# A change to a kernel

A Trainium2 kernel in raw Bass. Each change is traced through the code before it is run; then its result is given, and at the end why.

## The kernel

This version passes the check below. Parts that the changes do not touch are left out, as marked.

~~~python
import concourse.bass as bass
from concourse import mybir
from contextlib import ExitStack
F32 = mybir.dt.float32
BF16 = mybir.dt.bfloat16
F16 = mybir.dt.float16
I32 = mybir.dt.int32
U32 = mybir.dt.uint32
ALU = mybir.AluOpType
ACT = mybir.ActivationFunctionType
AX = mybir.AxisListType
ITEMS, CHANNELS, IMAGE = 64, 3, 64
# ... lines 13 to 17 left out
DIM = 256
ROWS = 1 + PATCHES + TEXT
HEADS, HEAD = 16, 16
EXPERTS, HIDDEN = 8, 512
# ... lines 22 to 24 left out
P = 128
CHUNKS = DIM // P
PER = 4
GROUPS = ITEMS // PER
SPAN = PER * ROWS
LOOP = 8
MASKED = -1e30
ROW = DIM + EXPERTS
# ... lines 33 to 40 left out
QK_SCALE, V_SCALE, P_SCALE = 32.0, 64.0, 4096.0
PAIRS = HEADS // 2
VCOLS = 2 * HEAD + 1
SIDE = HEADS - 1
TAG = 64
class Step:
    def __init__(self, b, turn=None, stride=LOOP):
        self.b, self.turn, self.stride = b, turn, stride
    def n(self, f):
        v = f(self.b)
        return v if self.turn is None else v + (f(self.b + self.stride) - v) * self.turn
FIRST_STEPS, LAST_STEP = 2 * LOOP, 4 * (GROUPS - 1) + 12
LOOP_TURNS = GROUPS // 2 - 3
def run_steps(eng, step):
# ... lines 55 to 59 left out
    for b in range(FIRST_STEPS + LOOP * LOOP_TURNS, LAST_STEP):
        step(Step(b))
def run_experts(eng, step):
    for e in range(2):
        step(Step(e))
    with eng.Fori(0, EXPERTS // 2 - 2) as turn:
        for e in range(2, 4):
            step(Step(e, turn, stride=2))
# ... lines 68 to 107 stand in the diff
    patch_rows = nc.dram_tensor("patch_rows", [ITEMS, PATCHES, DIM], F32).ap()
    stored = nc.dram_tensor("stored", [TOKENS, ROW], F32).ap()
    gate_rows = nc.dram_tensor("gate_rows", [EXPERTS, TOKENS], F32).ap()
    q_rows = nc.dram_tensor("q_rows", [2, DIM, SPAN], F16).ap()
    k_rows = nc.dram_tensor("k_rows", [2, DIM, SPAN], F16).ap()
    ctx = ExitStack()
    with ctx:
        def sb(name, shape, dt=F32):
            return ctx.enter_context(nc.sbuf_tensor(name, shape, dt))
        def sem(name):
            return ctx.enter_context(nc.semaphore(name))
        ident = sb("ident", [P, P])
# ... lines 120 to 140 left out
                return ap
        at = Carve()
        h = at(ITEMS, DIM, parts=ROWS)
        wq, wk, wv, wo = (at(CHUNKS, DIM) for _ in range(4))
        wgT = at(CHUNKS, EXPERTS)
        wg_rows = at(DIM, parts=EXPERTS)
# ... lines 147 to 152 stand in the diff
        K2 = [w.bitcast(F16).rearrange("p (a o t) -> p a o t", o=2, t=SPAN) for w in k2_words]
        working = at.at
        Q2 = [at(PAIRS, SPAN, dt=F16) for _ in range(2)]
        q_parts, k_parts = ([at(CHUNKS, SPAN, dt=F16) for _ in range(2)] for _ in range(2))
        xn = at(PER, DIM, parts=ROWS)
        xT = at(CHUNKS, SPAN)
        prob = [at(4, 4, ROWS, parts=ROWS) for _ in range(2)]
        probT = [at(4, 4, ROWS, dt=F16, parts=ROWS) for _ in range(2)]
        unnormed = at(HEADS, VCOLS, parts=ROWS)
        summed = at(HEADS, HEAD, parts=ROWS)
        attn = at(DIM, parts=ROWS)
        attn_nT = at(CHUNKS, ROWS)
        xn2 = [at(PER, ROW, parts=ROWS) for _ in range(2)]
        x2T = at(CHUNKS, SPAN)
        gate_sb = [at(SPAN, parts=EXPERTS) for _ in range(2)]
        top = at(4, 4, parts=ROWS)
        recip = at(HEADS, parts=ROWS)
# ... lines 170 to 176 left out
        pt.at = working
# ... lines 178 to 187 left out
        low, high, middle, count = (rt(1) for _ in range(4))
# ... lines 189 to 216 left out
        S = ctx.enter_context(nc.psum_tensor("S", [P, 4, 512], F32))
        R = [ctx.enter_context(nc.psum_tensor(f"R{i}", [P, 512], F32)) for i in range(2)]
        B6 = ctx.enter_context(nc.psum_tensor("B6", [P, 512], F32))
        B7 = ctx.enter_context(nc.psum_tensor("B7", [P, 512], F32))
        (s_weights, s_patchw, s_text, s_rows_in) = map(sem, ("s_weights", "s_patchw", "s_text", "s_rows_in"))
        s_images = [sem(f"s_images{i}") for i in range(2)]
        s_columns = sem("s_columns")
        s_build, s_const = sem("s_build"), sem("s_const")
        s_patch, s_patch_sb = sem("s_patch"), sem("s_patch_sb")
        s_patch_out = [sem(f"s_patch_out{i}") for i in range(2)]
        s_wgT, s_wgT_sb = sem("s_wgT"), sem("s_wgT_sb")
        s_ring = sem("s_ring")
        s_free = [sem(f"s_free{i}") for i in range(2)]
# ... lines 230 to 237 stand in the diff
        s_pow = [sem(f"s_pow{i}") for i in range(2)]
        s_rstd = [sem(f"s_rstd{i}") for i in range(2)]
        s_normed = [sem(f"s_normed{i}") for i in range(2)]
        s_bias, s_h_out = sem("s_bias"), sem("s_h_out")
        s_stored = [sem(f"s_stored{i}") for i in range(2)]
        s_gate_out = [sem(f"s_gate_out{i}") for i in range(2)]
        s_sc, s_consts2, s_build2 = map(sem, ("s_sc", "s_consts2", "s_build2"))
        s_dve, s_rowtop, s_abs, s_pe, s_count, s_total, s_expd = map(
            sem, ("s_dve", "s_rowtop", "s_abs", "s_pe", "s_count", "s_total", "s_expd"))
        s_slots, s_slotT, s_slotT_sb = map(sem, ("s_slots", "s_slotT", "s_slotT_sb"))
        s_match, s_onehot, s_list, s_number, s_index = map(
            sem, ("s_match", "s_onehot", "s_list", "s_number", "s_index"))
        s_raw = [sem(f"s_raw{i}") for i in range(2)]
        s_xg = [sem(f"s_xg{i}") for i in range(2)]
        s_ering, s_emoved = sem("s_ering"), sem("s_emoved")
        s_hidden, s_silu, s_hT = map(sem, ("s_hidden", "s_silu", "s_hT"))
        s_wexp, s_tokw, s_y, s_y_sb = map(sem, ("s_wexp", "s_tokw", "s_y", "s_y_sb"))
        s_added = [sem(f"s_added{i}") for i in range(2)]
        block = ctx.enter_context(nc.Block())
# ... lines 257 to 269 stand in the diff
            counts = [k if isinstance(k, int) else eng.to_reg(k) for k in n]
            eng.wait_ge(s_const, 1)
            return counts
        def tile_rows(t):
            return P if t < TILES - 1 else LAST
        @block.sync
        def _(sp):
            xv = x.rearrange("b c (g i) w -> b g c (i w)", g=GRID)
            for t in range(2):
                for c in range(CHANNELS):
                    sp.dma_start(images[t][:, c, :], xv[32 * t:32 * (t + 1), :, c, :]).then_inc(s_images[t], 16)
                if t == 0:
                    sp.dma_start(tokw, tok_W.rearrange("(k p) e -> p k e", p=P)).then_inc(s_patchw, 16)
# ... lines 283 to 295 left out
            for u in range(UNITS):
                t, j = divmod(u, GRID)
                sp.wait_ge(s_patch_sb, u + 1)
                sp.dma_start(by_row[P * t:P * (t + 1), j, :], patch_sb[u % 2]
                             ).then_inc(s_patch_out[u % 2], 16)
            for i in range(2):
                sp.wait_ge(s_patch_out[i], 16 * UNITS // 2)
            sp.dma_start(h[1:1 + PATCHES, :, :], patch_rows.rearrange("b n e -> n b e")).then_inc(s_rows_in, 16)
            def restack(kind, s, which, gpar, first=False):
                parts, rows = (q_parts, q_rows) if kind == "q" else (k_parts, k_rows)
                s_out, s_in, reads = (s_q_out, s_q_in, 4) if kind == "q" else (s_k_out, s_k_in, 8)
                for i in range(2):
                    wait_moved(sp, kind, s, which, i)
                if which(s.b) > 0:
                    sp.wait_ge(s_in, s.n(lambda b: 16 * reads * which(b)))
                for i in range(2):
# ... lines 312 to 318 stand in the diff
                            p0 = 64 * other + 32 * mine
                            sp.dma_start(Q2[gpar][p0:p0 + 32],
                                         rows[mine].rearrange("(a p) t -> p a t", p=32)).then_inc(s_in, 16)
                        else:
                            for o in range(2):
                                p0 = 64 * mine + 32 * other + 16 * o
                                sp.dma_start(K2[gpar][p0:p0 + 16, :, o, :],
# ... lines 326 to 333 stand in the diff
                g, k = divmod(b, PER)
                if k == 2 and 0 <= g - 1 < GROUPS:
                    rows = bass.ds(s.n(lambda b: b - 2 - PER), PER)
                    sp.wait_ge(s_res, s.n(lambda b: b - 2))
                    sp.dma_start(out.rearrange("b s c -> s b c")[:, rows, :], h[:, rows, :]).then_inc(s_h_out, 16)
                if k == 3 and 0 <= g - 2 < GROUPS:
                    par = g % 2
                    wait_moved(sp, "gate", s, lambda b: b // PER - 2)
                    sp.dma_start(gate_rows[:, bass.ds(s.n(lambda b: (b // PER - 2) * SPAN), SPAN)], gate_sb[par]
                                 ).then_inc(s_gate_out[par], 16)
                    wait_moved(sp, "gateT", s, lambda b: b // PER - 2)
                    sp.dma_start(stored.rearrange("(b s) c -> s b c", s=ROWS)[
                        :, bass.ds(s.n(lambda b: b - 3 - 2 * PER), PER), :], xn2[par]).then_inc(s_stored[par], 16)
# ... lines 347 to 355 left out
            sp.dma_start(sc, gate_rows.rearrange("e (g t) -> (e g) t", g=SEGS)).then_inc(s_sc, 16)
            def load_expert(s):
                par = s.b % 2
                if s.b >= 0:
                    sp.wait_ge(s_ering, s.n(lambda e: ering(e - 1, XG_TILES + W_TILES)))
                e = s.n(lambda e: e + 2)
                sp.dma_start(w1_raw[par], W1.rearrange("e (m p) c -> p e m c", p=P)[:, e]).then_inc(s_raw[par], 16)
                sp.dma_start(w3_raw[par], W3.rearrange("e (m p) c -> p e m c", p=P)[:, e]).then_inc(s_raw[par], 16)
                sp.dma_start(w2_raw[par], W2.rearrange("e (m p) c -> p e m c", p=P)[:, e]).then_inc(s_raw[par], 16)
            load_expert(Step(-2))
            load_expert(Step(-1))
            with sp.Fori(0, EXPERTS // 2 - 1) as turn:
                for e in range(2):
                    load_expert(Step(e, turn, stride=2))
            for i in range(2):
                sp.wait_ge(s_added[i], 16 * TILES * EXPERTS // 2)
        @block.gpsimd
        def _(pool):
# ... lines 374 to 379 stand in the diff
                      allow_small_or_imprecise_dtypes=True).then_inc(s_build, 1)
            pool.wait_ge(s_build, 1)
            pool.affine_select(out=ident[:, :], in_=ident[:, :], compare_op=ALU.not_equal, fill=1.0, base=0,
                               pattern=[[-1, P]], channel_multiplier=1)
            pool.affine_select(out=mask, in_=mask, compare_op=ALU.is_ge, fill=MASKED, base=0,
                               pattern=[[0, 4], [-1, ROWS]], channel_multiplier=1)
# ... lines 386 to 389 left out
            pool.tensor_copy(ident_b[:, :], ident[:, :]).then_inc(s_const, 1)
            def power(norm, count):
                pool.wait_ge(s_var[norm], count)
                pool.tensor_tensor(rstd[norm], spread[norm], minus_half, ALU.pow).then_inc(s_pow[norm], 1)
                pool.wait_ge(s_pow[norm], count)
                pool.tensor_tensor(shift[norm], minus_mean[norm], rstd[norm], ALU.mult).then_inc(s_rstd[norm], 1)
            def add_bias(g, count):
                pool.wait_ge(s_normed[0], count)
                rows = h[:, bass.ds(g * PER, PER), :]
                pool.tensor_tensor(rows, rows, bo_rep.unsqueeze(1).to_broadcast([ROWS, PER, DIM]), ALU.add
                                   ).then_inc(s_bias, 1)
            pool.wait_ge(s_weights, 16 * 6)
            for g in range(2):
                power(0, g + 1)
                add_bias(g, g + 1)
            def step(s):
# ... lines 406 to 415 stand in the diff
                                       recip.unsqueeze(2).to_broadcast([ROWS, HEADS, HEAD]), ALU.mult
                                       ).then_inc(s_norm, 1)
                if b % PER == 1 and b // PER + 2 < GROUPS:
                    power(0, s.n(lambda b: b // PER + 3))
                    add_bias(s.n(lambda b: b // PER + 2), s.n(lambda b: b // PER + 3))
                if b % PER == 2 and 0 <= b // PER - 1 < GROUPS:
# ... lines 422 to 482 left out
        def _(act):
            def move(dst, src, bank):
                act.activation(dst, src, ACT.Copy).then_inc(s_free[bank], 1)
            def high(dst, src, scale):
                act.activation(dst, src, ACT.Copy, scale=scale).then_inc(s_high, 1)
            for u in range(UNITS):
                if u >= 2:
                    act.wait_ge(s_patch, u - 1)
                act.wait_ge(s_ring, 2 * u + 1)
                move(patchT[u % 2][:, 0:4, :], R[0][:, :].rearrange("p (k n) -> p k n", k=4), 0)
# ... lines 493 to 526 stand in the diff
                    last = act.activation(dst[:, i, 0:DIM], h[:, g * PER + i, :], ACT.Identity,
                                          bias=shift[norm][:, i:i + 1], scale=rstd[norm][:, i:i + 1])
# ... lines 529 to 542 stand in the diff
                         .rearrange("p (j t) -> p j t", j=4), P_SCALE)
                if 1 <= b <= ITEMS:
                    if b > 1:
# ... lines 546 to 555 stand in the diff
                    act.wait_ge(s_pv, s.n(lambda b: b))
                    if b > 1:
                        act.wait_ge(s_norm, s.n(lambda b: b - 1))
# ... lines 559 to 570 stand in the diff
                if b % PER == 2 and 0 <= b // PER - 1 < GROUPS:
                    par = (b // PER - 1) % 2
# ... lines 573 to 584 stand in the diff
            def emove(i, dst, src):
                act.activation(dst, src, ACT.Copy).then_inc(s_emoved, 1)
            def weights(s, first):
                par = (s.b + 1) % 2
                for i in range(W_TILES):
                    act.wait_ge(s_ering, s.n(lambda e: ering(e, XG_TILES + i + 1)))
                    src = R[ering(s.b, XG_TILES + i) % 2]
                    if i < 4:
                        dst = (w1T if i < 2 else w3T)[par][:, i % 2, :]
# ... lines 594 to 598 left out
            def expert(s):
# ... lines 600 to 621 left out
                for t in range(TILES):
                    n = tile_rows(t)
                    act.wait_ge(s_y, s.n(lambda e: TILES * e + t + 1))
                    act.activation(y[par][0:n, t, :], (B6, B7)[t % 2][0:n, 0:DIM], ACT.Identity,
                                   scale=token_w[par][0:n, t:t + 1]).then_inc(s_y_sb, 1)
            run_experts(act, expert)
        @block.vector
        def _(dve):
# ... lines 630 to 646 left out
            def norm_stats(norm, g, count, later=True):
                for i in range(PER):
                    last = dve.bn_stats(stats[norm][:, i, :], h[:, g * PER + i, :])
                last.then_inc(s_stats[norm], 1)
                before, count = in_register(dve, [count - 1, count])
                dve.wait_ge(s_stats[norm], count)
                if later:
                    dve.wait_ge(s_normed[norm], before)
                for i in range(PER):
                    last = dve.bn_aggr(mean_var[norm][:, i, :], stats[norm][:, i, :])
                last.then_inc(s_aggr[norm], 1)
                dve.wait_ge(s_aggr[norm], count)
                dve.tensor_scalar(minus_mean[norm], mean_var[norm][:, :, 0], -1.0, None, ALU.mult)
# ... lines 660 to 726 stand in the diff
                chain[0] += 1
                ins.then_inc(s_dve, 1)
                dve.wait_ge(s_dve, chain[0])
            dve.wait_ge(s_sc, 16)
            dve.wait_ge(s_consts2, 1)
            dve.tensor_reduce(row_top, sc, AX.X, ALU.max).then_inc(s_rowtop, 1)
            dve.tensor_reduce(abs_top, sc, AX.X, ALU.max, apply_absolute_value=True).then_inc(s_rowtop, 1)
# ... lines 734 to 840 left out
        def _(pe):
            def ring_free(kind, s, which, i):
                pe.wait_ge(s_free[ring_tile(kind, which(s.b), i)[0]],
                           s.n(lambda b: ring_tile(kind, which(b), i)[1] - 1))
# ... lines 845 to 874 left out
            for c in range(CHUNKS):
                last = pe.transpose(B6[:, c * EXPERTS:(c + 1) * EXPERTS], wg_rows[:, c * P:(c + 1) * P],
                                    ident[0:EXPERTS, 0:EXPERTS])
            last.then_inc(s_wgT, 1)
            def also_moved(kind, s, which, next_bank):
# ... lines 880 to 945 stand in the diff
                    gpar, item = b // PER % 2, b % PER
# ... lines 947 to 964 stand in the diff
                    for j in range(4):
                        last = pe.transpose(dst[0:ROWS, ROWS * j:ROWS * (j + 1)],
                                            prob[(b - 1) % 2][:, r, j, :], ident[0:ROWS, 0:ROWS])
                    last.then_inc(s_ring, 1)
                def outputs(r):
                    wait_moved(pe, "probsT", s, lambda b: b - 1, r)
                    gpar, item = (b - 1) // PER % 2, (b - 1) % PER
                    for j in range(4):
                        head = 4 * r + j
                        dst = B7[0:ROWS, 0:VCOLS] if head == SIDE else \
                            B6[0:ROWS, VCOLS * head:VCOLS * (head + 1)]
                        for part in range(2):
                            last = pe.matmul(dst, probT[part][:, r, j, :], v[gpar][:, item, head, :],
                                             start=(part == 0), stop=(part == 1), skip_group_check=True)
                    if r == 3:
                        last.then_inc(s_pv, 1)
                if 1 <= b <= ITEMS:
# ... lines 982 to 1020 stand in the diff
            pe.wait_ge(s_consts2, 1)
            pe.wait_ge(s_dve, 1)
            pe.matmul(B7[:, DIM:DIM + EXPERTS], all_ones[0:1, :], top_row[0:1, :], start=True, stop=True
                      ).then_inc(s_pe, 1)
            with pe.Fori(0, BISECTIONS) as turn:
                pe.wait_ge(s_count, turn + 1)
# ... lines 1027 to 1031 left out
            pe.matmul(B7[:, DIM:DIM + EXPERTS], all_ones, own_sums, start=True, stop=True).then_inc(s_total, 1)
# ... lines 1033 to 1051 left out
            def weights(s):
                par = (s.b + 1) % 2
                pe.wait_ge(s_raw[par], s.n(lambda e: 48 * ((e + 1) // 2 + 1)))
                for i in range(W_TILES):
                    dst = ering_tile(s, XG_TILES + i)
# ... lines 1057 to 1067 left out
            def expert(s):
                par = s.b % 2
                pe.wait_ge(s_xg[par], s.n(lambda e: 16 * TILES * (e // 2 + 1)))
                for i in range(XG_TILES):
                    dst = ering_tile(s, i)
# ... lines 1073 to 1127 left out
~~~

## The check

Each version is built for the chip and then run in the instruction-level simulator with its race detector on. The run must end, and the outputs must be finite and agree with the reference within bounds. A version can fail by a data race, a semaphore race, a deadlock, NaN or inf, wrong values, a read of memory that it has not written, or a refusal by the build. The simulator fills memory that was never written with NaN and refuses most reads of bytes that still belong to an earlier tile.

## Change 1, to the kernel above

~~~diff
--- before.py
+++ after.py
@@ -68,40 +68,28 @@
     for e in range(EXPERTS - 2, EXPERTS):
         step(Step(e))
 SPLIT = ("probsT", "q", "k", "v")
+def pieces(b, lot):
+    g, k = divmod(b, PER)
+    kinds = ([("k", g + 1, lot)], [("v", g + 1, lot)],
+             [("gate", g - 2, 0)] if lot else [("xT", g + 2, 0), ("xT", g + 2, 1)],
+             [("q", g + 2, 1), ("x2T", g - 1, 0), ("x2T", g - 1, 1)] if lot else
+             [("gateT", g - 2, 0), ("q", g + 2, 0)])[k]
+    return [t for t in kinds if 0 <= t[1] < GROUPS]
 def ring_tiles(b):
-    g, k = divmod(b, PER)
-    tiles = []
-    if 1 <= b <= ITEMS:
-        tiles += [("probsT", b - 1)] * 4
-    if k == 0 and g + 1 < GROUPS:
-        tiles += [("k", g + 1)] * 2
-    if k == 1 and g + 1 < GROUPS:
-        tiles += [("v", g + 1)] * 2
-    if k == 2:
-        if g + 2 < GROUPS:
-            tiles += [("xT", g + 2)] * 2
-        if 0 <= g - 2 < GROUPS:
-            tiles += [("gate", g - 2)]
-    if k == 3:
-        if 0 <= g - 2 < GROUPS:
-            tiles += [("gateT", g - 2)]
-        if g + 2 < GROUPS:
-            tiles += [("q", g + 2)] * 2
-        if 0 <= g - 1 < GROUPS:
-            tiles += [("x2T", g - 1)] * 2
-    if 2 <= b < ITEMS + 2:
-        tiles += [("attnT", b - 2)]
-    return tiles
+    probs = [("probsT", b - 1, r) for r in range(4)] if 1 <= b <= ITEMS else []
+    attn = [("attnT", b - 2, 0)] if 2 <= b < ITEMS + 2 else []
+    return attn + probs[0:2] + pieces(b, 0) + probs[2:4] + pieces(b, 1)
 UNITS = 2 * GRID
-FIRST_PIECES = (("xT", 0), ("q", 0), ("k", 0), ("v", 0), ("xT", 1), ("q", 1))
+FIRST_PIECES = [(_kind, _g, _i) for _kind, _g in (("xT", 0), ("q", 0), ("k", 0), ("v", 0), ("xT", 1), ("q", 1))
+                for _i in range(2)]
 RING_AT = {}
 SPLIT_AT = {}
 _n, _m = 2 * UNITS, 0
-for _t in [_t for _t in FIRST_PIECES for _ in range(2)] + [_t for _b in range(LAST_STEP) for _t in ring_tiles(_b)]:
-    RING_AT.setdefault(_t, _n)
+for _t in FIRST_PIECES + [_t for _b in range(LAST_STEP) for _t in ring_tiles(_b)]:
+    RING_AT[_t] = _n
     _n += 1
     if _t[0] in SPLIT:
-        SPLIT_AT.setdefault(_t, _m)
+        SPLIT_AT[_t] = _m
         _m += 1
 def build(nc, x, txt, tok_W, tok_b, cls_token, Wq, Wk, Wv, Wo, bo, Wg, W1, W2, W3, out):
     out_rows = out.rearrange("b s c -> (b s) c")
@@ -147,6 +135,7 @@
         bo_rep = at(DIM, parts=ROWS)
         mask = at(4, ROWS, dt=BF16, parts=ROWS)
         minus_half = at(PER, parts=ROWS)
+        minus_one = at(HEADS, parts=ROWS)
         v = [at(PER, HEADS, VCOLS, dt=F16, parts=ROWS) for _ in range(2)]
         K2_WORDS = PAIRS * 2 * SPAN // 2
         k2_words = [at(K2_WORDS) for _ in range(2)]
@@ -230,8 +219,8 @@
         s_high = sem("s_high")
         s_q_out, s_q_in, s_k_out, s_k_in = map(sem, ("s_q_out", "s_q_in", "s_k_out", "s_k_in"))
         s_scores, s_max, s_sub, s_exp = map(sem, ("s_scores", "s_max", "s_sub", "s_exp"))
-        s_pv, s_unnormed, s_recip, s_summed, s_norm, s_proj, s_res = map(
-            sem, ("s_pv", "s_unnormed", "s_recip", "s_summed", "s_norm", "s_proj", "s_res"))
+        s_pv, s_unnormed, s_summed, s_norm, s_proj, s_res = map(
+            sem, ("s_pv", "s_unnormed", "s_summed", "s_norm", "s_proj", "s_res"))
         s_stats = [sem(f"s_stats{i}") for i in range(2)]
         s_aggr = [sem(f"s_aggr{i}") for i in range(2)]
         s_var = [sem(f"s_var{i}") for i in range(2)]
@@ -257,13 +246,13 @@
         XG_TILES, W_TILES = TILES // 2, 6
         EXPERT_TILES = XG_TILES + W_TILES
         def ring_tile(kind, which, i=0):
-            n = RING_AT[(kind, which)] + i
+            n = RING_AT[(kind, which, i)]
             return n % 2, n // 2 + 1
         def wait_moved(eng, kind, s, which, i=0):
             eng.wait_ge(s_free[ring_tile(kind, which(s.b), i)[0]],
                         s.n(lambda b: ring_tile(kind, which(b), i)[1]))
         def filled(kind, which, i=0):
-            return RING_AT[(kind, which)] + i + 1
+            return RING_AT[(kind, which, i)] + 1
         def ering(e, i):
             return W_TILES + e * EXPERT_TILES + i
         def in_register(eng, n):
@@ -312,7 +301,7 @@
                     sp.dma_start(rows[i].rearrange("(c p) t -> p c t", p=P), parts[i]).then_inc(s_out, 16)
                 sp.wait_ge(s_out, s.n(lambda b: 32 * (which(b) + 1)))
                 if which(s.b) >= 2:
-                    sp.wait_ge(s_scores, s.n(lambda b: PER * (which(b) - 1)))
+                    sp.wait_ge(s_scores, s.n(lambda b: 4 * PER * (which(b) - 1)))
                 for mine in range(2):
                     for other in range(2):
                         if kind == "q":
@@ -326,8 +315,8 @@
                                              rows[mine].rearrange("(a o p) t -> o p a t", o=2, p=16)[o]
                                              ).then_inc(s_in, 16)
             sp.wait_ge(s_const, 1)
-            for kind, which in FIRST_PIECES:
-                if kind in ("q", "k"):
+            for kind, which, i in FIRST_PIECES:
+                if kind in ("q", "k") and i == 1:
                     restack(kind, Step(0), lambda b: which, which % 2)
             def step(s):
                 b = s.b
@@ -374,6 +363,7 @@
             pool.memset(ident[:, :], 0.0)
             pool.memset(mask, 0.0)
             pool.memset(minus_half, -0.5)
+            pool.memset(minus_one, -1.0)
             for i in range(2):
                 pool.memset(k2_words[i], 0.0)
             pool.iota(iota_f[:, :], pattern=[[1, P]], base=0, channel_multiplier=0,
@@ -406,10 +396,9 @@
                 b = s.b
                 if 2 <= b < ITEMS + 2:
                     pool.wait_ge(s_unnormed, s.n(lambda b: b - 1))
-                    pool.tensor_tensor(summed, unnormed[:, :, 0:HEAD], unnormed[:, :, HEAD:2 * HEAD], ALU.add
-                                       ).then_inc(s_summed, 1)
+                    pool.tensor_tensor(summed, unnormed[:, :, 0:HEAD], unnormed[:, :, HEAD:2 * HEAD], ALU.add)
+                    pool.tensor_tensor(recip, unnormed[:, :, VCOLS - 1], minus_one, ALU.pow).then_inc(s_summed, 1)
                     pool.wait_ge(s_summed, s.n(lambda b: b - 1))
-                    pool.wait_ge(s_recip, s.n(lambda b: b - 1))
                     if b > 2:
                         pool.wait_ge(s_ring, s.n(lambda b: filled("attnT", b - 3)))
                     pool.tensor_tensor(attn.rearrange("p (h d) -> p h d", d=HEAD), summed,
@@ -493,34 +482,27 @@
                 act.wait_ge(s_ring, 2 * u + 2)
                 move(patchT[u % 2][:, 4:6, :], R[1][:, 0:2 * P].rearrange("p (k n) -> p k n", k=2), 1)
             act.wait_ge(s_const, 1)
-            def piece(kind, s, which, gpar):
-                def tile(i):
-                    act.wait_ge(s_ring, s.n(lambda b: filled(kind, which(b), i)))
-                    return R[ring_tile(kind, which(s.b), i)[0]]
-                def bank(i):
-                    return ring_tile(kind, which(s.b), i)[0]
+            def piece(kind, s, which, gpar, i):
+                bank = ring_tile(kind, which(s.b), i)[0]
+                if kind in ("q", "k") and i == 0 and which(s.b) > 0:
+                    act.wait_ge(s_q_out if kind == "q" else s_k_out, s.n(lambda b: 32 * which(b)))
+                if kind == "gate" and which(s.b) >= 2:
+                    act.wait_ge(s_gate_out[gpar], s.n(lambda b: 16 * (which(b) // 2)))
+                act.wait_ge(s_ring, s.n(lambda b: filled(kind, which(b), i)))
                 if kind == "xT":
-                    for i in range(2):
-                        move(xT[:, i, :], tile(i)[:, 0:SPAN], bank(i))
+                    move(xT[:, i, :], R[bank][:, 0:SPAN], bank)
                 if kind in ("q", "k"):
-                    if which(s.b) > 0:
-                        act.wait_ge(s_q_out if kind == "q" else s_k_out, s.n(lambda b: 32 * which(b)))
-                    for i in range(2):
-                        high((q_parts if kind == "q" else k_parts)[0][:, i, :], tile(i)[:, 0:SPAN], QK_SCALE)
+                    high((q_parts if kind == "q" else k_parts)[0][:, i, :], R[bank][:, 0:SPAN], QK_SCALE)
                 if kind == "v":
-                    for i in range(2):
-                        high(v[gpar][:, 2 * i:2 * i + 2, :, 0:HEAD],
-                             tile(i)[0:ROWS, :].rearrange("p (i h d) -> p i h d", i=2, d=HEAD), V_SCALE)
+                    high(v[gpar][:, 2 * i:2 * i + 2, :, 0:HEAD],
+                         R[bank][0:ROWS, :].rearrange("p (i h d) -> p i h d", i=2, d=HEAD), V_SCALE)
                 if kind == "x2T":
-                    for i in range(2):
-                        move(x2T[:, i, :], tile(i)[:, 0:SPAN], bank(i))
+                    move(x2T[:, i, :], R[bank][:, 0:SPAN], bank)
                 if kind == "gate":
-                    if which(s.b) >= 2:
-                        act.wait_ge(s_gate_out[gpar], s.n(lambda b: 16 * (which(b) // 2)))
-                    move(gate_sb[gpar], tile(0)[0:EXPERTS, 0:SPAN], bank(0))
+                    move(gate_sb[gpar], R[bank][0:EXPERTS, 0:SPAN], bank)
                 if kind == "gateT":
                     move(xn2[gpar][:, :, DIM:ROW],
-                         tile(0)[0:ROWS, 0:PER * EXPERTS].rearrange("p (i e) -> p i e", i=PER), bank(0))
+                         R[bank][0:ROWS, 0:PER * EXPERTS].rearrange("p (i e) -> p i e", i=PER), bank)
             def norm_rows(norm, g, dst, count):
                 act.wait_ge(s_rstd[norm], count)
                 for i in range(PER):
@@ -529,14 +511,23 @@
                 last.then_inc(s_normed[norm], 1)
             act.wait_ge(s_text, 16 * 9)
             act.wait_ge(s_rows_in, 16)
-            for kind, which in FIRST_PIECES:
-                if kind == "xT":
+            for kind, which, i in FIRST_PIECES:
+                if kind == "xT" and i == 0:
                     if which > 0:
                         act.wait_ge(s_ring, filled("xT", 0, 1))
                     norm_rows(0, which, xn, which + 1)
-                piece(kind, Step(0), lambda b: which, which % 2)
+                piece(kind, Step(0), lambda b: which, which % 2, i)
+            def lot(s, n):
+                for kind, which, i in pieces(s.b, n):
+                    piece(kind, s, lambda b, lag=which - s.b // PER: b // PER + lag, which % 2, i)
             def step(s):
                 b = s.b
+                if 2 <= b < ITEMS + 2:
+                    if b > 2:
+                        act.wait_ge(s_proj, s.n(lambda b: b - 2))
+                    act.wait_ge(s_ring, s.n(lambda b: filled("attnT", b - 2)))
+                    bank = ring_tile("attnT", b - 2)[0]
+                    move(attn_nT, R[bank][:, 0:2 * ROWS].rearrange("p (c t) -> p c t", c=2), bank)
                 def turned(r):
                     act.wait_ge(s_ring, s.n(lambda b: filled("probsT", b - 1, r)))
                     high(probT[0][:, r], R[ring_tile("probsT", b - 1, r)[0]][0:ROWS, 0:SPAN]
@@ -546,10 +537,7 @@
                         act.wait_ge(s_pv, s.n(lambda b: b - 1))
                     turned(0)
                     turned(1)
-                if b < ITEMS:
-                    act.wait_ge(s_sub, s.n(lambda b: b + 1))
-                    act.activation(prob[b % 2], prob[b % 2], ACT.Exp, scale=HEAD ** -0.5 / QK_SCALE ** 2
-                                   ).then_inc(s_exp, 1)
+                lot(s, 0)
                 if 1 <= b <= ITEMS:
                     turned(2)
                     turned(3)
@@ -559,12 +547,11 @@
                     act.activation(unnormed[:, 0:SIDE, :], B6[0:ROWS, 0:SIDE * VCOLS]
                                    .rearrange("p (h d) -> p h d", d=VCOLS), ACT.Copy)
                     act.activation(unnormed[:, SIDE, :], B7[0:ROWS, 0:VCOLS], ACT.Copy).then_inc(s_unnormed, 1)
-                seen = set()
-                for kind, which in ring_tiles(b):
-                    if kind not in ("probsT", "attnT") and kind not in seen:
-                        seen.add(kind)
-                        lag = which - b // PER
-                        piece(kind, s, lambda b, lag=lag: b // PER + lag, which % 2)
+                lot(s, 1)
+                if b < ITEMS:
+                    act.wait_ge(s_sub, s.n(lambda b: 4 * b + 4))
+                    act.activation(prob[b % 2], prob[b % 2], ACT.Exp, scale=HEAD ** -0.5 / QK_SCALE ** 2
+                                   ).then_inc(s_exp, 1)
                 if b % PER == 1 and b // PER + 2 < GROUPS:
                     act.wait_ge(s_ring, s.n(lambda b: filled("xT", b // PER + 1, 1)))
                     norm_rows(0, s.n(lambda b: b // PER + 2), xn, s.n(lambda b: b // PER + 3))
@@ -573,12 +560,6 @@
                     if b // PER - 1 >= 2:
                         act.wait_ge(s_stored[par], s.n(lambda b: 16 * ((b // PER - 1) // 2)))
                     norm_rows(1, s.n(lambda b: b // PER - 1), xn2[par], s.n(lambda b: b // PER))
-                if 2 <= b < ITEMS + 2:
-                    if b > 2:
-                        act.wait_ge(s_proj, s.n(lambda b: b - 2))
-                    act.wait_ge(s_ring, s.n(lambda b: filled("attnT", b - 2)))
-                    bank = ring_tile("attnT", b - 2)[0]
-                    move(attn_nT, R[bank][:, 0:2 * ROWS].rearrange("p (c t) -> p c t", c=2), bank)
             run_steps(act, step)
             act.wait_ge(s_dve, OWN_TOP)
             act.activation(work[0], sc, ACT.Exp, bias=own_top).then_inc(s_expd, 1)
@@ -660,67 +641,71 @@
                 dve.tensor_scalar(spread[norm], mean_var[norm][:, :, 1], EPS, None, ALU.add
                                   ).then_inc(s_var[norm], 1)
             def take_low(dst, tile, parts, scale, kind, s, which, i):
-                dve.wait_ge(s_high, s.n(lambda b: SPLIT_AT[(kind, which(b))] + i + 1))
+                dve.wait_ge(s_high, s.n(lambda b: SPLIT_AT[(kind, which(b), i)] + 1))
                 dve.scalar_tensor_tensor(dst, tile, scale, parts, ALU.mult, ALU.subtract
                                          ).then_inc(s_free[ring_tile(kind, which(s.b), i)[0]], 1)
-            def piece(kind, s, which, gpar):
-                for i in range(2):
-                    tile = R[ring_tile(kind, which(s.b), i)[0]]
-                    if kind in ("q", "k"):
-                        parts = q_parts if kind == "q" else k_parts
-                        take_low(parts[1][:, i, :], tile[:, 0:SPAN], parts[0][:, i, :], QK_SCALE, kind, s, which, i)
-                    if kind == "v":
-                        items = v[gpar][:, 2 * i:2 * i + 2]
-                        take_low(items[:, :, :, HEAD:2 * HEAD],
-                            tile[0:ROWS, :].rearrange("p (i h d) -> p i h d", i=2, d=HEAD),
-                            items[:, :, :, 0:HEAD], V_SCALE, kind, s, which, i)
+            def piece(kind, s, which, gpar, i):
+                tile = R[ring_tile(kind, which(s.b), i)[0]]
+                if kind in ("q", "k"):
+                    parts = q_parts if kind == "q" else k_parts
+                    take_low(parts[1][:, i, :], tile[:, 0:SPAN], parts[0][:, i, :], QK_SCALE, kind, s, which, i)
+                if kind == "v":
+                    items = v[gpar][:, 2 * i:2 * i + 2]
+                    take_low(items[:, :, :, HEAD:2 * HEAD],
+                             tile[0:ROWS, :].rearrange("p (i h d) -> p i h d", i=2, d=HEAD),
+                             items[:, :, :, 0:HEAD], V_SCALE, kind, s, which, i)
             dve.wait_ge(s_text, 16 * 9)
             dve.wait_ge(s_rows_in, 16)
             dve.wait_ge(s_const, 1)
             for g in range(2):
                 norm_stats(0, g, g + 1, later=g > 0)
-            for kind, which in FIRST_PIECES:
-                piece(kind, Step(0), lambda b: which, which % 2)
+            for kind, which, i in FIRST_PIECES:
+                piece(kind, Step(0), lambda b: which, which % 2, i)
+            def lot(s, n):
+                for kind, which, i in pieces(s.b, n):
+                    piece(kind, s, lambda b, lag=which - s.b // PER: b // PER + lag, which % 2, i)
             def step(s):
                 b = s.b
+                def scores(r):
+                    return S[0:ROWS, r, 0:SPAN].rearrange("p (j t) -> p j t", j=4)
+                def largest(r):
+                    if b < ITEMS:
+                        dve.wait_ge(s_scores, s.n(lambda b: 4 * b + r + 1))
+                        dve.tensor_reduce(top[:, r, :], scores(r), AX.X, ALU.max).then_inc(s_max, 1)
+                def turned(r):
+                    if 1 <= b <= ITEMS:
+                        take_low(probT[1][:, r], R[ring_tile("probsT", b - 1, r)[0]][0:ROWS, 0:SPAN]
+                                 .rearrange("p (j t) -> p j t", j=4), probT[0][:, r], P_SCALE,
+                                 "probsT", s, lambda b: b - 1, r)
+                largest(0)
+                turned(0)
+                largest(1)
+                turned(1)
+                if 2 <= b < ITEMS + 2:
+                    if (b - 2) % PER == 0:
+                        dve.wait_ge(s_bias, s.n(lambda b: (b - 2) // PER + 1))
+                    dve.wait_ge(s_proj, s.n(lambda b: b - 1))
+                    row = h[:, s.n(lambda b: b - 2), :]
+                    dve.tensor_tensor(row, row, B7[0:ROWS, DIM:2 * DIM], ALU.add).then_inc(s_res, 1)
+                largest(2)
+                turned(2)
+                lot(s, 0)
+                largest(3)
+                turned(3)
                 if b < ITEMS:
-                    scores = S[0:ROWS, :, 0:SPAN].rearrange("p r (j t) -> p r j t", j=4)
-                    dve.wait_ge(s_scores, s.n(lambda b: b + 1))
-                    dve.tensor_reduce(top, scores, AX.X, ALU.max).then_inc(s_max, 1)
-                    dve.wait_ge(s_max, s.n(lambda b: b + 1))
                     if b >= 2:
                         dve.wait_ge(s_ring, s.n(lambda b: filled("probsT", b - 2, 3)))
-                    dve.tensor_tensor(prob[b % 2], scores, top.unsqueeze(3).to_broadcast([ROWS, 4, 4, ROWS]),
-                                      ALU.subtract).then_inc(s_sub, 1)
-                def turned(r):
-                    take_low(probT[1][:, r], R[ring_tile("probsT", b - 1, r)[0]][0:ROWS, 0:SPAN]
-                        .rearrange("p (j t) -> p j t", j=4), probT[0][:, r], P_SCALE, "probsT", s, lambda b: b - 1, r)
-                if 1 <= b <= ITEMS:
-                    turned(0)
-                    turned(1)
-                if 2 <= b < ITEMS + 2:
-                    dve.wait_ge(s_unnormed, s.n(lambda b: b - 1))
-                    dve.reciprocal(recip, unnormed[:, :, VCOLS - 1]).then_inc(s_recip, 1)
-                if 3 <= b < ITEMS + 3:
-                    if (b - 3) % PER == 0:
-                        dve.wait_ge(s_bias, s.n(lambda b: (b - 3) // PER + 1))
-                    dve.wait_ge(s_proj, s.n(lambda b: b - 2))
-                    row = h[:, s.n(lambda b: b - 3), :]
-                    dve.tensor_tensor(row, row, B7[0:ROWS, DIM:2 * DIM], ALU.add).then_inc(s_res, 1)
+                    for r in range(4):
+                        dve.wait_ge(s_max, s.n(lambda b: 4 * b + r + 1))
+                        dve.tensor_tensor(prob[b % 2][:, r], scores(r),
+                                          top[:, r, :].unsqueeze(2).to_broadcast([ROWS, 4, ROWS]),
+                                          ALU.subtract).then_inc(s_sub, 1)
+                lot(s, 1)
                 if b % PER == 0 and b // PER + 2 < GROUPS:
                     norm_stats(0, s.n(lambda b: b // PER + 2), s.n(lambda b: b // PER + 3))
                 if b % PER == 2 and 0 <= b // PER - 1 < GROUPS:
                     dve.wait_ge(s_res, s.n(lambda b: b // PER * PER))
                     norm_stats(1, s.n(lambda b: b // PER - 1), s.n(lambda b: b // PER), later=b // PER > 1)
-                if 1 <= b <= ITEMS:
-                    turned(2)
-                    turned(3)
-                seen = set()
-                for kind, which in ring_tiles(b):
-                    if kind in ("q", "k", "v") and kind not in seen:
-                        seen.add(kind)
-                        lag = which - b // PER
-                        piece(kind, s, lambda b, lag=lag: b // PER + lag, which % 2)
             run_steps(dve, step)
             chain = [0]
             def then(ins):
@@ -880,66 +865,53 @@
                 for i in range(2 if kind != "gate" else 1):
                     if ring_tile(kind, which(s.b), i)[0] != next_bank:
                         wait_moved(pe, kind, s, which, i)
-            def piece(kind, s, which, gpar):
-                def tile(i):
+            def piece(kind, s, which, gpar, i):
+                bank = ring_tile(kind, which(s.b), i)[0]
+                dst = R[bank]
+                if kind in ("xT", "x2T"):
+                    norm, rows = (0, xn) if kind == "xT" else (1, xn2[gpar])
+                    pe.wait_ge(s_normed[norm], s.n(lambda b: which(b) + 1))
                     ring_free(kind, s, which, i)
-                    return R[ring_tile(kind, which(s.b), i)[0]]
-                if kind == "xT":
-                    pe.wait_ge(s_normed[0], s.n(lambda b: which(b) + 1))
-                    for i in range(2):
-                        dst = tile(i)
-                        for j in range(PER):
-                            last = pe.transpose(dst[:, ROWS * j:ROWS * (j + 1)], xn[:, j, P * i:P * (i + 1)],
-                                                ident[0:ROWS, 0:ROWS])
-                        last.then_inc(s_ring, 1)
+                    for j in range(PER):
+                        last = pe.transpose(dst[:, ROWS * j:ROWS * (j + 1)], rows[:, j, P * i:P * (i + 1)],
+                                            ident[0:ROWS, 0:ROWS])
                 if kind in ("q", "k"):
                     w = wq if kind == "q" else wk
-                    also_moved("xT", s, which, ring_tile(kind, which(s.b))[0])
-                    for i in range(2):
-                        dst = tile(i)
+                    also_moved("xT", s, which, bank)
+                    ring_free(kind, s, which, i)
+                    for k in range(CHUNKS):
+                        last = pe.matmul(dst[:, 0:SPAN], w[:, k, P * i:P * (i + 1)], xT[:, k, :],
+                                         start=(k == 0), stop=(k == CHUNKS - 1))
+                if kind == "v":
+                    ring_free(kind, s, which, i)
+                    for j in range(2):
                         for k in range(CHUNKS):
-                            last = pe.matmul(dst[:, 0:SPAN], w[:, k, P * i:P * (i + 1)], xT[:, k, :],
+                            last = pe.matmul(dst[0:ROWS, DIM * j:DIM * (j + 1)],
+                                             xT[:, k, ROWS * (2 * i + j):ROWS * (2 * i + j + 1)], wv[:, k, :],
                                              start=(k == 0), stop=(k == CHUNKS - 1))
-                        last.then_inc(s_ring, 1)
-                if kind == "v":
-                    for i in range(2):
-                        dst = tile(i)
-                        for j in range(2):
-                            for k in range(CHUNKS):
-                                last = pe.matmul(dst[0:ROWS, DIM * j:DIM * (j + 1)],
-                                                 xT[:, k, ROWS * (2 * i + j):ROWS * (2 * i + j + 1)], wv[:, k, :],
-                                                 start=(k == 0), stop=(k == CHUNKS - 1))
-                        last.then_inc(s_ring, 1)
-                if kind == "x2T":
-                    pe.wait_ge(s_normed[1], s.n(lambda b: which(b) + 1))
-                    for i in range(2):
-                        dst = tile(i)
-                        for j in range(PER):
-                            last = pe.transpose(dst[:, ROWS * j:ROWS * (j + 1)],
-                                                xn2[gpar][:, j, P * i:P * (i + 1)], ident[0:ROWS, 0:ROWS])
-                        last.then_inc(s_ring, 1)
                 if kind == "gate":
-                    also_moved("x2T", s, which, ring_tile("gate", which(s.b))[0])
-                    dst = tile(0)
+                    also_moved("x2T", s, which, bank)
+                    ring_free(kind, s, which, i)
                     for k in range(CHUNKS):
                         last = pe.matmul(dst[0:EXPERTS, 0:SPAN], wgT[:, k, :], x2T[:, k, :],
                                          start=(k == 0), stop=(k == CHUNKS - 1))
-                    last.then_inc(s_ring, 1)
                 if kind == "gateT":
-                    bank = ring_tile("gateT", which(s.b))[0]
-                    assert s.turn is None or ring_tile("gate", which(s.b))[0] == bank
-                    free, = in_register(pe, [s.n(lambda b: ring_tile("gateT", which(b))[1] - 1)])
+                    router, free = in_register(pe, [s.n(lambda b: ring_tile("gate", which(b))[1]),
+                                                    s.n(lambda b: ring_tile("gateT", which(b))[1] - 1)])
+                    if ring_tile("gate", which(s.b))[0] != bank:
+                        pe.wait_ge(s_free[1 - bank], router)
                     pe.wait_ge(s_free[bank], free)
-                    also_moved("gate", s, which, bank)
-                    dst = R[bank]
                     for j in range(PER):
                         last = pe.transpose(dst[0:ROWS, EXPERTS * j:EXPERTS * (j + 1)],
                                             gate_sb[gpar][:, ROWS * j:ROWS * (j + 1)],
                                             ident[0:EXPERTS, 0:EXPERTS])
-                    last.then_inc(s_ring, 1)
-            for kind, which in FIRST_PIECES:
-                piece(kind, Step(0), lambda b: which, which % 2)
+                last.then_inc(s_ring, 1)
+            for kind, which, i in FIRST_PIECES:
+                piece(kind, Step(0), lambda b: which, which % 2, i)
             pe.wait_ge(s_wgT_sb, 1)
+            def lot(s, n, tiles=slice(None)):
+                for kind, which, i in pieces(s.b, n)[tiles]:
+                    piece(kind, s, lambda b, lag=which - s.b // PER: b // PER + lag, which % 2, i)
             def step(s):
                 b = s.b
                 if b < ITEMS:
@@ -947,18 +919,26 @@
                     if item == 0:
                         pe.wait_ge(s_q_in, s.n(lambda b: 16 * 4 * (b // PER + 1)))
                         pe.wait_ge(s_k_in, s.n(lambda b: 16 * 8 * (b // PER + 1)))
-                    if b > 0:
-                        pe.wait_ge(s_sub, s.n(lambda b: b))
                     for r in range(4):
+                        if b > 0:
+                            pe.wait_ge(s_sub, s.n(lambda b: 4 * b - 3 + r))
                         pe.matmul(S[0:ROWS, r, 0:SPAN], ident_b[0:ROWS, 0:ROWS],
                                   mask.rearrange("p j t -> p (j t)"), start=True, stop=False,
                                   skip_group_check=True)
-                    for a in range(PAIRS):
-                        last = pe.matmul(S[0:ROWS, a // 2, 2 * ROWS * (a % 2):2 * ROWS * (a % 2 + 1)],
-                                         Q2[gpar][:, a, ROWS * item:ROWS * (item + 1)],
-                                         K2[gpar][:, a, :, ROWS * item:ROWS * (item + 1)],
-                                         start=False, stop=(a % 2 == 1), skip_group_check=True)
-                    last.then_inc(s_scores, 1)
+                        for a in (2 * r, 2 * r + 1):
+                            last = pe.matmul(S[0:ROWS, r, 2 * ROWS * (a % 2):2 * ROWS * (a % 2 + 1)],
+                                             Q2[gpar][:, a, ROWS * item:ROWS * (item + 1)],
+                                             K2[gpar][:, a, :, ROWS * item:ROWS * (item + 1)],
+                                             start=False, stop=(a % 2 == 1), skip_group_check=True)
+                        last.then_inc(s_scores, 1)
+                if 2 <= b < ITEMS + 2:
+                    pe.wait_ge(s_norm, s.n(lambda b: b - 1))
+                    ring_free("attnT", s, lambda b: b - 2, 0)
+                    dst = R[ring_tile("attnT", b - 2)[0]]
+                    for c in range(CHUNKS):
+                        last = pe.transpose(dst[:, ROWS * c:ROWS * (c + 1)], attn[:, P * c:P * (c + 1)],
+                                            ident[0:ROWS, 0:ROWS])
+                    last.then_inc(s_ring, 1)
                 def turn(r):
                     ring_free("probsT", s, lambda b: b - 1, r)
                     dst = R[ring_tile("probsT", b - 1, r)[0]]
@@ -982,39 +962,28 @@
                     pe.wait_ge(s_exp, s.n(lambda b: b))
                     turn(0)
                     turn(1)
-                    if b > 1:
-                        pe.wait_ge(s_unnormed, s.n(lambda b: b - 1))
+                if 2 <= b < ITEMS + 2:
+                    wait_moved(pe, "attnT", s, lambda b: b - 2)
+                    pe.wait_ge(s_unnormed, s.n(lambda b: b - 1))
+                    if b > 2:
+                        pe.wait_ge(s_res, s.n(lambda b: b - 2))
+                    for c in range(CHUNKS):
+                        last = pe.matmul(B7[0:ROWS, DIM:2 * DIM], attn_nT[:, c, :], wo[:, c, :],
+                                         start=(c == 0), stop=(c == CHUNKS - 1))
+                    last.then_inc(s_proj, 1)
+                lot(s, 0)
+                if 1 <= b <= ITEMS:
                     outputs(0)
                     turn(2)
                     outputs(1)
                     turn(3)
                     outputs(2)
-                    if b > 2:
-                        pe.wait_ge(s_res, s.n(lambda b: b - 2))
+                lot(s, 1, slice(0, 1))
+                if 1 <= b <= ITEMS:
+                    if b > 1:
+                        pe.wait_ge(s_res, s.n(lambda b: b - 1))
                     outputs(3)
-                seen = set()
-                for kind, which in ring_tiles(b):
-                    if kind not in ("probsT", "attnT") and kind not in seen:
-                        seen.add(kind)
-                        lag = which - b // PER
-                        piece(kind, s, lambda b, lag=lag: b // PER + lag, which % 2)
-                if 2 <= b < ITEMS + 2:
-                    pe.wait_ge(s_norm, s.n(lambda b: b - 1))
-                    ring_free("attnT", s, lambda b: b - 2, 0)
-                    dst = R[ring_tile("attnT", b - 2)[0]]
-                    for c in range(CHUNKS):
-                        last = pe.transpose(dst[:, ROWS * c:ROWS * (c + 1)], attn[:, P * c:P * (c + 1)],
-                                            ident[0:ROWS, 0:ROWS])
-                    last.then_inc(s_ring, 1)
-                    wait_moved(pe, "attnT", s, lambda b: b - 2)
-                    if b <= ITEMS:
-                        pe.wait_ge(s_unnormed, s.n(lambda b: b))
-                    else:
-                        pe.wait_ge(s_res, b - 2)
-                    for c in range(CHUNKS):
-                        last = pe.matmul(B7[0:ROWS, DIM:2 * DIM], attn_nT[:, c, :], wo[:, c, :],
-                                         start=(c == 0), stop=(c == CHUNKS - 1))
-                    last.then_inc(s_proj, 1)
+                lot(s, 1, slice(1, None))
             run_steps(pe, step)
             pe.wait_ge(s_rowtop, 1)
             pe.transpose(B7[0:1, 0:P], row_top, ident[:, :]).then_inc(s_pe, 1)
~~~

### Trace

1. Hunks in order.
- Ring tables: key is (kind, which, i); order per step is attnT, probs 0-1, lot 0, probs 2-3, lot 1.
- `minus_one`: 16 fp32 per partition, set by the GpSimd engine.
- `s_recip` goes; `ring_tile` and `filled` take the new key.
- SP: `s_scores` threshold times 4; first restacks at i == 1.
- GpSimd: `recip` by pow, one increment for two operations.
- ACT: one tile per piece; attnT move first, exp late.
- DVE: per-bank maxima and subtractions, residual of item b-2, new lot order.
- PE: per-bank scores, attnT and projection early, pieces in lots, B7 guards changed.

2. Does the ring stay linear under the hardware loop? A steady group has 16 probsT + 4 attnT + 2 each of k, v, xT, q, x2T + gate + gateT = 32 tiles. Eight steps give 64, an even count, so banks are fixed and counts rise by 32 per bank. Looped steps are 16 to 55, groups 4 to 13, where `g + 2 <= 15` and `g - 2 >= 2`: every kind exists. Buffer parities repeat every two groups. Linear.

3. Does each producer follow ring order? PE issues attnT, turn 0, turn 1, lot 0, turn 2, turn 3, lot 1's first tile, then the rest. That is the table. ACT: attnT, turned 0-1, `lot(s, 0)`, turned 2-3, `lot(s, 1)`, so `s_high` matches SPLIT_AT.

4. DVE departs: `turned(2)` comes before `lot(s, 0)`. Can it hang or misorder `s_free`? Steady k=0: attnT n, p0 n+1, p1 n+2, k0 n+3, p2 n+4, p3 n+5. Filling p2 needs n+2 freed, done by `turned(1)`. ACT's high copy of k0 needs only `s_ring`. So `turned(2)` proceeds, then k0, then p3, whose fill needs k0 free; `turned(3)` follows lot 0. Steady k=3: gateT n+3, q0 n+4, p2 n+5, p3 n+6. p2 needs gateT freed by ACT; p3 needs q0 freed. In groups 0 and 1 gateT is absent: q0 n+3, p2 n+4, again different banks. A bank never has two unfreed tiles because of `ring_free`, so ACT and DVE increments of one `s_free` are ordered.

5. Scores. PE waits `4 * b - 3 + r`; item b-1's subtraction r brings `s_sub` to 4(b-1)+r+1, the same number. b=1, r=0: 1. b=63, r=3: 252. `largest(r)` waits 4b+r+1, bank r's own increment. Both later accesses hit bank r after PE finished it, while PE works in other banks. Each bank gets its mask matmul with start=True first, then its two pairs without. `top[:, r, :]` is rewritten only after `s_scores`, which follows `s_sub`. Exp waits 4b+4, and the subtraction waits for `filled("probsT", b - 2, 3)` before reusing `prob`. Shapes [ROWS,4,ROWS] against top broadcast agree. SP's 16(which-1) is all items of group which-2: Q2/K2 reuse is protected.

6. B7 is shared by head 15 and the projection. Step b: projection waits `s_unnormed >= b-1` (ACT has read item b-2) and `s_res >= b-2` (item b-3 read). `outputs(3)` waits `s_res >= b-1`, the residual of item b-2. ACT's B7 read follows `s_pv >= b`, after that residual. So no two engines meet in B7. b=2 uses 1, none, 1; b=65 uses 64 and 63, with no outputs. B6 is rewritten from `outputs(0)` after the same `s_unnormed` wait. A start=True clears bits only after the other group is complete.

7. Could the early projection hang? It needs attnT moved; that move needs `s_proj >= b-2`, from the previous step. attnT needs `s_norm >= b-1`, from unnormed b-1, made in ACT's step b-1 ahead of lot 1. DVE's residual sits before `largest(2)`, whose bank was filled earlier. `outputs(3)` behind one lot 1 tile: k1 needs p2 freed, done. q1 likewise. ACT's `s_pv` wait precedes its lot 1, but PE fills that tile without ACT's lot 1. For k=3, x2T1 needs q1 freed by DVE after its subtractions, which need only scores already issued. No cycle.

8. GpSimd: the removed `s_recip` wait is replaced by `s_summed` on the pow. The unmarked add writes partitions that the same core handles, and precedes the pow on the queue; each core reads its own partitions, so the Trainium skill's cross-core warning in its GPSIMD engine reference does not bite. `minus_one` is memset before the iota that raises `s_build`, waited on. Operands are all [ROWS,16] SBUF; column 32 is the sum column. Rewriting `recip` comes after `s_unnormed`, whose writer waited on the former `s_norm`.

9. Data reuse. xT is rewritten at k=2 after `s_ring` passes k and v of g+1. v[gpar] is rewritten at 4g+1, after item 4g-1's outputs in step 4g. `q_parts` waits for 32·which at i=0, and DVE follows `s_high`. x2T is rewritten after gate in ring order. ProbT waits `s_pv`.

10. Residual users: norm_stats(1) at b=4g+2 needs 4g; DVE has reached b-1=4g+1, or 64=4g at b=66. SP's b-2 equals 4g. `s_bias` for item b-2 is the matching group.

11. Tail: b=66 gate 14, b=67 gateT 14 next in ring, so opposite banks; `if ring_tile("gate", ...)[0] != bank` waits on `s_free[1 - bank]` for the router count. b=67 x2T 15, b=70 gate 15 with `also_moved`, b=71 gateT 15 likewise. In the steady loop gate and gateT are four apart, one bank, covered by `free`.

12. Left out: SP's later restack calls, the Carve limit (64 bytes growth) and any other use of `s_recip`. The printed lines give no contradiction.

13. Weighing: the riskiest access is PE's write of head 15 into B7 while DVE may read the projection there; `pe.wait_ge(s_res, s.n(lambda b: b - 1))` closes it. The DVE order against the ring is closed by bank alternation in step 4. The forecast is a pass.

Verdict before the run: it passes the check (chance of passing: 85 in 100).

### Result

The version passed the check.

## Why change 1 passed

A near version deadlocked:

~~~text
DeadlockException: Deadlock detected!
simulate(): machine quiescent with 26 timeline(s) still parked — deadlock:
  core 0 I-1323: parked on SemWait { wait: SyncWait { sync_type: semaphore, id: 127, ant_name: Some("s_pv"), wait_mode: sem_ge_imm, wait_value: Some(7), wait_reg: None }, receive_overhead_ns: 4 }
  core 0 I-171: parked on SemWait { wait: SyncWait { sync_type: semaphore, id: 117, ant_name: Some("s_free1"), wait_mode: sem_ge_imm, wait_value: Some(39), wait_reg: None }, receive_overhead_ns: 0 }
[cut]
~~~

From that version to this one:

~~~diff
--- before.py
+++ after.py
@@ -910,6 +910,6 @@
                 piece(kind, Step(0), lambda b: which, which % 2, i)
             pe.wait_ge(s_wgT_sb, 1)
-            def lot(s, n):
-                for kind, which, i in pieces(s.b, n):
+            def lot(s, n, tiles=slice(None)):
+                for kind, which, i in pieces(s.b, n)[tiles]:
                     piece(kind, s, lambda b, lag=which - s.b // PER: b // PER + lag, which % 2, i)
             def step(s):
@@ -979,9 +979,10 @@
                     turn(3)
                     outputs(2)
-                lot(s, 1)
+                lot(s, 1, slice(0, 1))
                 if 1 <= b <= ITEMS:
                     if b > 1:
                         pe.wait_ge(s_res, s.n(lambda b: b - 1))
                     outputs(3)
+                lot(s, 1, slice(1, None))
             run_steps(pe, step)
             pe.wait_ge(s_rowtop, 1)
~~~

PE queues `outputs(3)`, which raises `s_pv`, among the lot 1 tiles. ACT waits for `s_pv` before its own `lot(s, 1)`. DVE frees a q tile only after ACT's high copy (`dve.wait_ge(s_high, ...)`).

At b = 7 (g = 1, k = 3) lot 1 is q1, x2T0, x2T1. This is the first lot 1 with more than one tile. The ring order is p2, p3, q1, x2T0, x2T1, so q1 reuses p2's bank and x2T1 reuses q1's.

The near version issued all three before `outputs(3)`. PE then waited for q1's bank, DVE for ACT's high copy of q1, and ACT for `s_pv`, which sat behind PE's wait. The message prints `s_pv` with wait value 7, which is ACT's wait at b = 7. It also prints `s_free1` with 39. If the patch stage used 16 tiles (GRID is not printed), x2T1 is tile 79, on bank 1, and `79 // 2` gives 39, which is PE's wait for that bank. SP's `wait_moved` for q1 (tile 77) in `restack` carries the same value. The message does not name the engine, but either wait is held by the same unfreed q1.

`lot(s, 1, slice(0, 1))` leaves only q1 ahead of `outputs(3)`. q1 needs p2 freed, and ACT's high copy for `turned(2)` precedes its `s_pv` wait. `lot(s, 1, slice(1, None))` puts x2T0 and x2T1 behind the increment. The rule comes from the code's waits and the message.

On a chip. No chip run of this version is shown, and a pass in the simulator leaves that open.

The trace in hindsight. The forecast was right. Step 7 decided it: it saw that only one lot 1 tile stands before `outputs(3)` and that this tile needs p2. It never said why the next tiles must come after, so the cycle through ACT stayed unnamed.

Step 7 is false in "which need only scores already issued": the subtractions also wait on `s_ring` for `filled("probsT", b - 2, 3)`. Freeing q1 further needs `s_high` from ACT's lot 1.

Step 4 is false in "ACT's high copy of k0 needs only `s_ring`": for which > 0 it also waits for `s_k_out` at 32 * which.

The pass settles the restack order, space and `s_recip` doubts of step 12 for the simulator. Step 12 named its left-out lines.

To carry over. When ring tiles are placed ahead of a signalling instruction on one queue, find for each tile who frees its bank, and check that this engine's chain does not wait for that very signal. Start with the first step whose lot has enough tiles to reuse a bank within the lot.
